# A change to a kernel

A Trainium2 kernel in Tile for eight cores. Each change is traced through the code before it is run; then its result is given, and at the end why.

## The inputs

From the reference program:

~~~python
kernel_name = 'mk_metaformer_d1_conv_nchw768_r4_2f63f2'
_drawn_inputs = setup_float32
def setup_float32(seed: int=0):
    np.random.seed(seed)
    _w = jnp.asarray
    def _rec_inputs():
        import jax
        import jax.numpy as jnp
        _gk = jax.random.key(0)
        x = -0.0002221 + 1 * jax.random.normal(jax.random.fold_in(_gk, 1), (8, 192, 16, 16), jnp.float32)
        return x
    x = _rec_inputs()
    def _L0_conv_setup():
        import jax, jax.numpy as jnp
        import numpy as np
        K = 7
        PAD = K // 2
        EPS = 1e-12
        def _offsets():
            offs = []
            offs += [(i, i) for i in range(K)]
            offs += [(i, K // 2) for i in range(K)]
            offs += [(i, K - 1 - i) for i in range(K)]
            offs += [(K // 2, i) for i in range(K)]
            return offs
        key = jax.random.key(0)
        k1, k2, k3 = jax.random.split(key, 3)
        B, C, H, W = (8, 192, 16, 16)
        OUT_C = 192
        feature = jax.random.normal(k1, (B, C, H, W), dtype=jnp.float32)
        conv_w = jax.random.normal(k2, (OUT_C, C + 4 * K), dtype=jnp.float32) * 0.02
        conv_b = jax.random.normal(k3, (OUT_C,), dtype=jnp.float32) * 0.02
        return {'feature': feature, 'conv_w': conv_w, 'conv_b': conv_b}
    _L0_conv_all = _L0_conv_setup()
    _L0_conv_in = {k: v for k, v in _L0_conv_all.items() if k in ('conv_w', 'conv_b')}
    del _L0_conv_all
    def _L0_ffn_setup():
        import jax, jax.numpy as jnp
        import numpy as np
        E = 8
        TOP_K = 2
        CAP_RATIO = 1.2
        key = jax.random.key(0)
        k1, k2, k3, k4 = jax.random.split(key, 4)
        B, L, D, H = (2, 512, 192, 512)
        x = jax.random.normal(k1, (B, L, D), dtype=jnp.float32)
        Wg = jax.random.normal(k2, (D, E), dtype=jnp.float32) * 0.02
        W1 = jax.random.normal(k3, (E, D, 2 * H), dtype=jnp.float32) * 0.02
        W2 = jax.random.normal(k4, (E, H, D), dtype=jnp.float32) * 0.02
        return {'x': x, 'Wg': Wg, 'W1': W1, 'W2': W2}
    _L0_ffn_all = _L0_ffn_setup()
    _L0_ffn_in = {k: v for k, v in _L0_ffn_all.items() if k in ('Wg', 'W1', 'W2')}
    del _L0_ffn_all
    return {'x': x, 'L0_conv_conv_w': _L0_conv_in['conv_w'], 'L0_conv_conv_b': _L0_conv_in['conv_b'], 'L0_ffn_Wg': _L0_ffn_in['Wg'], 'L0_ffn_W1': _L0_ffn_in['W1'], 'L0_ffn_W2': _L0_ffn_in['W2']}
def setup_float32(seed=0):
    import zlib
    import numpy as np
    out = dict(_drawn_inputs(seed))
    spreads = {}
    factors = {'L0_conv_conv_b': 2.894, 'L0_ffn_Wg': 5.361, 'L0_ffn_W1': 4.639, 'L0_ffn_W2': 4.642}
    for name, (base, spread) in spreads.items():
        noise = np.random.default_rng([zlib.crc32(name.encode()), seed]).standard_normal(out[name].shape)
        drawn = base * np.exp(spread * noise) if base else spread * noise
        out[name] = jnp.asarray(drawn.astype(out[name].dtype))
    for name, factor in factors.items():
        out[name] = (out[name] * factor).astype(out[name].dtype)
    return out
def setup_inputs():
    return {k: jnp.asarray(v).astype(jnp.bfloat16) for k, v in setup_float32(0).items()}
~~~

## The kernel

This version passes the check below.

~~~python
import numpy as np
import concourse.bass as bass
from concourse import mybir
from concourse.libnrt import PhysicalAddress, get_dma_mask_from_physical, logical_to_physical_core_id
F32 = mybir.dt.float32
BF16 = mybir.dt.bfloat16
U32 = mybir.dt.uint32
ALU = mybir.AluOpType
ACTF = mybir.ActivationFunctionType
POOL = mybir.EngineType.Pool
ORDERED = {mybir.EngineType.PE, mybir.EngineType.DVE, mybir.EngineType.Activation}
B, C, HW = 8, 192, 256
E, H = 8, 512
CAP = 307
PAD = 52
GROUPS = [list(range(8))]
def input_shard_spec():
    return {"x": (("core_a", "core_b", "hbm"), None, None, None)}
def offsets():
    K = 7
    o = [(i, i) for i in range(K)] + [(i, 3) for i in range(K)]
    o += [(i, K - 1 - i) for i in range(K)] + [(3, i) for i in range(K)]
    return [(r - 3, c - 3) for r, c in o]
def valid_table():
    t = np.zeros((128, 2, 28), np.float32)
    for blk in range(2):
        for p in range(128):
            h, w = divmod(blk * 128 + p, 16)
            for k, (dr, dc) in enumerate(offsets()):
                t[p, blk, k] = 0 <= h + dr < 16 and 0 <= w + dc < 16
    return t.reshape(128, 56)
def kernel(tc, ins, outs):
    nc = tc.nc
    x, out = ins["x"], outs[0]
    cw_d, cb_d = ins["L0_conv_conv_w"], ins["L0_conv_conv_b"]
    wg_d, w1_d, w2_d = ins["L0_ffn_Wg"], ins["L0_ffn_W1"], ins["L0_ffn_W2"]
    vt_d = nc.inline_tensor(valid_table(), name="valid_tab")
    with (
        tc.sbuf_pool(name="c", bufs=1) as cp,
        tc.sbuf_pool(name="wk", bufs=3) as wk,
        tc.psum_pool(name="ps", bufs=1) as ps,
        tc.manual_schedule(engines=ORDERED),
    ):
        xc = cp.tile([96, 2, 256], BF16, name="xc")
        nc.sync.dma_start(xc[:], x[0].rearrange("(j p) h w -> p j (h w)", p=96))
        cw = cp.tile([96, 2, 220], BF16, name="cw")
        nc.scalar.dma_start(cw[:], cw_d.rearrange("(j p) c -> p j c", p=96))
        wcT = cp.tile([29, 192], BF16, name="wcT")
        nc.sync.dma_start(wcT[28:29, :], cb_d.rearrange("(a c) -> a c", a=1))
        vt = cp.tile([128, 2, 28], F32, name="vt")
        nc.sync.dma_start(vt[:], vt_d[:, :].rearrange("p (b k) -> p b k", b=2))
        w1, w2 = [], []
        def load_expert(e):
            a = cp.tile([128, 3, 512], BF16, name=f"w1_{e}")
            for hlf in range(2):
                nc.sync.dma_start(a[64 * hlf:64 * hlf + 64],
                                  w1_d[e, :, 512 * hlf:512 * hlf + 512].rearrange("(j p) f -> p j f", p=64))
            b = cp.tile([128, 4, 192], BF16, name=f"w2_{e}")
            nc.sync.dma_start(b[:], w2_d[e].rearrange("(p b) d -> p b d", b=4))
            w1.append(a)
            w2.append(b)
        wg = cp.tile([128, 3, 8], BF16, name="wg")
        wgl = cp.tile([128, 2, 8], BF16, name="wgl")
        nc.gpsimd.memset(wgl[:], 0.0)
        load_expert(0)
        for hlf in range(2):
            nc.sync.dma_start(wg[64 * hlf:64 * hlf + 64], wg_d.rearrange("(j p) e -> p j e", p=64))
        nc.sync.dma_start(wgl[:, 0, :], wg_d[0:128, :])
        nc.sync.dma_start(wgl[0:64, 1, :], wg_d[128:192, :])
        for e in range(1, E):
            load_expert(e)
        warm = cp.tile([1, 1], F32, name="warm")
        nc.vector.memset(warm[:], 0.0)
        nc.scalar.activation(warm[:], warm[:], ACTF.Silu)
        shift = cp.tile([128, 384], BF16, name="shift")
        nc.vector.memset(shift[:], 1.0)
        nc.gpsimd.affine_select(shift[:], shift[:], [[-1, 384]], ALU.is_equal, 0.0, base=128, channel_multiplier=1)
        ident = shift[:, 128:256]
        cen = cp.tile([96, 96], BF16, name="cen")
        nc.vector.tensor_scalar(cen[:], ident[:96, :96], 192.0, -1.0, op0=ALU.mult, op1=ALU.add)
        neg1 = cp.tile([96, 96], BF16, name="neg1")
        nc.vector.memset(neg1[:], -1.0)
        ones = cp.tile([128, 128], BF16, name="ones")
        nc.vector.memset(ones[:], 1.0)
        mh = cp.tile([128, 4], F32, name="mh")
        nc.vector.memset(mh[:], -0.5)
        prods = cp.tile([96, 13, 2, PAD + 256], BF16, name="prods")
        nc.vector.memset(prods[:, :, :, 0:PAD], 0.0)
        nc.vector.memset(prods[:, :, :, PAD + 204:PAD + 256], 0.0)
        corrT = cp.tile([29, 256], BF16, name="corrT")
        nc.gpsimd.memset(corrT[:], 1.0)
        lo = cp.tile([128, 2, 256], BF16, name="lo")
        nc.gpsimd.memset(lo[:, :, 192:256], 0.0)
        tri = cp.tile([128, 128], BF16, name="tri")
        nc.gpsimd.memset(tri[:], 1.0)
        nc.gpsimd.affine_select(tri[:], tri[:], [[1, 128]], ALU.is_ge, 0.0, base=0, channel_multiplier=-1)
        iota8 = cp.tile([128, 8], F32, name="iota8")
        nc.gpsimd.iota(iota8[:], [[1, 8]], base=0, channel_multiplier=0, allow_small_or_imprecise_dtypes=True)
        below = cp.tile([8, 8], BF16, name="below")
        nc.gpsimd.memset(below[:], 1.0)
        nc.gpsimd.affine_select(below[:], below[:], [[1, 8]], ALU.is_gt, 0.0, base=0, channel_multiplier=-1)
        cps = ps.tile([96, 2, 256], F32, name="cps", tag="g", bufs=3)
        for j in range(2):
            for i in range(2):
                nc.tensor.matmul(cps[:, j, :], (cen if i == j else neg1)[:], xc[:, i, :], start=(i == 0), stop=(i == 1))
        X = ps.tile([128, 2, 192], F32, name="X", tag="g", bufs=3)
        for blk in range(2):
            for j in range(2):
                nc.tensor.matmul(X[:, blk, 96 * j:96 * j + 96], xc[:, j, 128 * blk:128 * blk + 128], ident[:96, :96],
                                 start=(blk + j == 0), stop=True, skip_group_check=True)
        cc_ = cp.tile([96, 2, 256], BF16, name="cc_")
        nc.scalar.mul(cc_[:, 0, :], cps[:, 0, :], 1.0 / 192)
        nc.vector.tensor_scalar(cc_[:, 1, :], cps[:, 1, :], 1.0 / 192, None, op0=ALU.mult)
        WT = cp.tile([96, 2, 192], BF16, name="WT")
        wps = ps.tile([96, 2, 192], BF16, name="wps", tag="u", bufs=2)
        for oj in range(2):
            for j in range(2):
                nc.tensor.transpose(wps[:, j, 96 * oj:96 * oj + 96], cw[:, oj, 96 * j:96 * j + 96], ident[:96, :96])
        wcps = ps.tile([28, 192], BF16, name="wcps", tag="u", bufs=2)
        for oj in range(2):
            nc.tensor.transpose(wcps[:, 96 * oj:96 * oj + 96], cw[:, oj, 192:220], ident[:96, :96])
        corr = ps.tile([128, 2, 28], F32, name="corr", tag="y0")
        R0 = ps.tile([128, 2], F32, name="R0", tag="m")
        def window(k, n0, j):
            return prods[:, k, j, PAD + n0:PAD + n0 + 128]
        nc.scalar.activation(prods[:, 12, :, PAD:PAD + 256], cps[:], ACTF.Square, scale=1.0 / 192)
        for blk in range(2):
            for j in range(2):
                nc.tensor.matmul(R0[:, blk:blk + 1], window(12, 128 * blk, j), ones[:96, 0:1],
                                 start=(j == 0), stop=(j == 1))
        nc.scalar.copy(WT[:], wps[:])
        nc.scalar.copy(wcT[0:28, :], wcps[:])
        offs = offsets()
        flat = [dr * 16 + dc for dr, dc in offs]
        half = [(o, s) for o, s in enumerate(flat) if s > 0]
        index = {dd: o for o, dd in enumerate(offs)}
        pooled = {2, 5}
        def product(k):
            o, s = half[k]
            eng = nc.gpsimd if k in pooled else nc.vector
            eng.tensor_tensor(prods[:, k, :, PAD:PAD + 256 - s], cc_[:, :, 0:256 - s], cc_[:, :, s:256], ALU.mult)
        def product_sums(k):
            o, s = half[k]
            neg = index[(-offs[o][0], -offs[o][1])]
            for blk in range(2):
                for col, n0 in ((o, 128 * blk), (neg, 128 * blk - s)):
                    for j in range(2):
                        nc.tensor.matmul(corr[:, blk, col:col + 1], window(k, n0, j), ones[:96, 0:1],
                                         start=(j == 0), stop=(j == 1))
        order = [k for k in range(12) if k not in pooled]
        product(2)
        for k in order[:3]:
            product(k)
            product_sums(k)
        pw = cp.tile([128, 2, 2], F32, name="pw")
        rq = cp.tile([128, 2, 2], F32, name="rq")
        nc.vector.tensor_scalar(pw[:, 0, :], R0[:], 1.0 / 192, 1e-6, op0=ALU.mult, op1=ALU.add)
        nc.vector.tensor_copy(pw[:, 1, :], R0[:])
        nc.gpsimd.tensor_tensor(rq[:].rearrange("p a b -> p (a b)"), pw[:].rearrange("p a b -> p (a b)"), mh[:],
                                ALU.pow)
        product(5)
        r = rq[:, 0, :]
        for k in order[3:6]:
            product(k)
            product_sums(k)
        q = cp.tile([128, 2, 1], F32, name="q")
        nc.vector.scalar_tensor_tensor(q[:, :, 0], r, 1e12, rq[:, 1, :], ALU.mult, ALU.min)
        qq = cp.tile([128, 2, 2], BF16, name="qq")
        nc.vector.tensor_copy(qq[:, 0, :], q[:, :, 0])
        nc.vector.tensor_tensor(qq[:, 1, :], q[:, :, 0], qq[:, 0, :], ALU.subtract)
        WC = ps.tile([128, 2, 192], F32, name="WC", tag="g", bufs=3)
        for blk in range(2):
            for j in range(2):
                nc.tensor.matmul(WC[:, blk, :], cc_[:, j, 128 * blk:128 * blk + 128], WT[:, j, :],
                                 start=(j == 0), stop=(j == 1))
        rwc = cp.tile([128, 2, 192], F32, name="rwc")
        for blk in range(2):
            nc.scalar.mul(rwc[:, blk, :], WC[:, blk, :], rq[:, 0, blk:blk + 1])
        qs = ps.tile([128, 28, 2, 2], F32, name="qs", tag="y1")
        for o, s in enumerate(flat):
            nc.tensor.matmul(qs[:, o], shift[:, 128 + s:256 + s], qq[:], start=True, stop=(s == 0),
                             skip_group_check=True)
            if s > 0:
                nc.tensor.matmul(qs[:, o, :, 0], shift[:, s:128 + s], qq[:, :, 1], start=False, stop=True,
                                 skip_group_check=True)
            elif s < 0:
                nc.tensor.matmul(qs[:, o, :, 1], shift[:, 256 + s:384 + s], qq[:, :, 0], start=False, stop=True,
                                 skip_group_check=True)
        for k in order[6:]:
            product(k)
            product_sums(k)
        for k in sorted(pooled):
            product_sums(k)
        qh = cp.tile([128, 2, 28], F32, name="qh")
        nc.vector.tensor_copy(qh[:], qs[:, :, 0, :].rearrange("p o b -> p b o"))
        nc.vector.tensor_tensor(qh[:], qh[:], qs[:, :, 1, :].rearrange("p o b -> p b o"), ALU.add)
        nc.vector.tensor_tensor(qh[:], qh[:], vt[:], ALU.mult)
        nc.vector.tensor_tensor(qh[:], qh[:], q[:].to_broadcast([128, 2, 28]), ALU.mult)
        for col in range(3, 28, 7):
            nc.scalar.copy(corr[:, :, col], R0[:])
        corrm = cp.tile([128, 2, 28], BF16, name="corrm")
        nc.vector.tensor_tensor(corrm[:], corr[:], qh[:], ALU.mult)
        cT = ps.tile([28, 256], BF16, name="cT", tag="m")
        for blk in range(2):
            nc.tensor.transpose(cT[:, 128 * blk:128 * blk + 128], corrm[:, blk, :], ident)
        nc.vector.tensor_copy(corrT[0:28, :], cT[:])
        for blk in range(2):
            nc.tensor.matmul(X[:, blk, :], corrT[:, 128 * blk:128 * blk + 128], wcT[:], start=False, stop=True,
                             skip_group_check=True)
        acc = cp.tile([128, 2, 192], F32, name="acc")
        st = cp.tile([128, 2, 6], F32, name="st")
        mv = cp.tile([128, 2, 2], F32, name="mv")
        r2 = cp.tile([128, 2, 1], F32, name="r2")
        nmr = cp.tile([128, 2, 1], F32, name="nmr")
        xln = cp.tile([128, 2, 192], F32, name="xln")
        hh = cp.tile([128, 2, 3, 2, 64], BF16, name="hh")
        xT = cp.tile([128, 3, 256], BF16, name="xT")
        lT = cp.tile([128, 2, 256], BF16, name="lT")
        for blk in range(2):
            nc.vector.tensor_tensor(acc[:, blk, :], X[:, blk, :], rwc[:, blk, :], ALU.add)
            nc.vector.bn_stats(st[:, blk, :], acc[:, blk, :])
            nc.vector.bn_aggr(mv[:, blk, :], st[:, blk, :])
            nc.vector.tensor_scalar(r2[:, blk, :], mv[:, blk, 1:2], 1e-5, None, op0=ALU.add)
            nc.gpsimd.tensor_tensor(r2[:, blk, :], r2[:, blk, :], mh[:, 0:1], ALU.pow)
        for blk in range(2):
            nc.vector.tensor_scalar(hh[:, blk], acc[:, blk, :].rearrange("p (j a c) -> p j a c", j=3, a=1)
                                    .to_broadcast([128, 3, 2, 64]), mv[:, blk, 0:1], r2[:, blk, :],
                                    op0=ALU.subtract, op1=ALU.mult)
            nc.vector.scalar_tensor_tensor(nmr[:, blk, :], mv[:, blk, 0:1], -1.0, r2[:, blk, :], ALU.mult, ALU.mult)
            nc.scalar.activation(xln[:, blk, :], acc[:, blk, :], ACTF.Identity, bias=nmr[:, blk, :],
                                 scale=r2[:, blk, :])
        def to_channels(blk):
            cols = slice(128 * blk, 128 * blk + 128)
            xTp = ps.tile([128, 3, 128], BF16, name="xTp", tag="u", bufs=2)
            for j in range(3):
                nc.tensor.transpose(xTp[:, j, :], hh[:, blk, j].rearrange("p a c -> p (a c)"), ident)
            nc.vector.tensor_copy(xT[:, :, cols], xTp[:])
            nc.vector.tensor_tensor(lo[:, blk, 0:192].rearrange("p (j c) -> p j c", j=3),
                                    xln[:, blk, :].rearrange("p (j c) -> p j c", j=3), hh[:, blk, :, 0, :],
                                    ALU.subtract)
            lTp = ps.tile([128, 2, 128], BF16, name="lTp", tag="m")
            for j in range(2):
                nc.tensor.transpose(lTp[:, j, :], lo[:, blk, 128 * j:128 * j + 128], ident)
            nc.scalar.copy(lT[:, :, cols], lTp[:])
        lgs = cp.tile([128, 2, 8], F32, name="lgs")
        mx = cp.tile([128, 2, 8], F32, name="mx")
        mi = cp.tile([128, 2, 8], U32, name="mi")
        mif = cp.tile([128, 2, 2, 1], F32, name="mif")
        oh = cp.tile([128, 4, 8], BF16, name="oh")
        ohv = oh[:].rearrange("p (b k) e -> p b (k e)", b=2)
        mine = cp.tile([1, 16], BF16, name="mine")
        every = cp.tile([8, 16], BF16, name="every")
        lower = cp.tile([8, 1, 128], BF16, name="lower")
        ohw = cp.tile([128, 4, 8], F32, name="ohw")
        wt = cp.tile([128, 2, 8], F32, name="wt")
        nc.vector.tensor_scalar(wg[:], wg[:], 0.5, None, op0=ALU.mult)
        def logits():
            lg = ps.tile([128, 2, 8], F32, name="lg", tag="y1")
            for blk in range(2):
                cols = slice(128 * blk, 128 * blk + 128)
                for j in range(3):
                    nc.tensor.matmul(lg[:, blk, :], xT[:, j, cols], wg[:, j, :], start=(j == 0), stop=False)
                for j in range(2):
                    nc.tensor.matmul(lg[:, blk, :], lT[:, j, cols], wgl[:, j, :], start=False, stop=(j == 1))
            return lg
        def route(lg):
            nc.vector.tensor_copy(lgs[:], lg[:])
            for blk in range(2):
                nc.vector.max(mx[:, blk, :], lgs[:, blk, :])
                nc.vector.max_index(mi[:, blk, :], mx[:, blk, :], lgs[:, blk, :])
            nc.vector.tensor_copy(mif[:].rearrange("p b k o -> p b (k o)"), mi[:, :, 0:2])
            nc.vector.tensor_tensor(oh[:], iota8[:].unsqueeze(1).to_broadcast([128, 4, 8]),
                                    mif[:].rearrange("p b k o -> p (b k) o").to_broadcast([128, 4, 8]), ALU.is_equal)
        def counts():
            cntp = ps.tile([1, 16], F32, name="cntp", tag="m")
            for blk in range(2):
                nc.tensor.matmul(cntp[:], ones[:, 0:1], ohv[:, blk, :], start=(blk == 0), stop=(blk == 1))
            nc.vector.tensor_copy(mine[:], cntp[:])
            with tc.collective(replica_groups=GROUPS, shared_outs=[every[:]], sems=1, stream="cnt") as cc:
                (recv,) = cc.sems
                inc = cc.remote_dma_broadcast_einops(every[:], mine[:], remote_sem=recv, repeat="R p f -> S (R p) f")
                cc.wait_inc(recv, inc, acquire=[every[:]])
            pid = nc.gpsimd.partition_id()
            nc.gpsimd.tensor_copy(lower[:], below[:, bass.ds(pid, 1)].unsqueeze(2).to_broadcast([8, 1, 128]))
        def route_weights():
            dd = cp.tile([128, 2, 1], F32, name="dd")
            nc.vector.tensor_tensor(dd[:], mx[:, :, 0:1], mx[:, :, 1:2], ALU.subtract)
            th = cp.tile([128, 2, 1], F32, name="th")
            nc.scalar.activation(th[:], dd[:], ACTF.Tanh, scale=0.5)
            w12 = cp.tile([128, 2, 2, 1], F32, name="w12")
            nc.vector.tensor_scalar(w12[:, :, 0, :], th[:], 0.5, 0.5, op0=ALU.mult, op1=ALU.add)
            nc.vector.tensor_scalar(w12[:, :, 1, :], th[:], -0.5, 0.5, op0=ALU.mult, op1=ALU.add)
            nc.vector.tensor_tensor(ohw[:], oh[:], w12[:].rearrange("p b k o -> p (b k) o").to_broadcast([128, 4, 8]),
                                    ALU.mult)
        def capacity():
            pos = ps.tile([128, 2, 16], F32, name="pos", tag="m")
            for blk in range(2):
                nc.tensor.matmul(pos[:, blk, :], tri[:], ohv[:, blk, :], start=True, stop=False)
                if blk:
                    nc.tensor.matmul(pos[:, blk, :], ones[:], ohv[:, 0, :], start=False, stop=False)
                nc.tensor.matmul(pos[:, blk, :], lower[:, 0, :], every[:], start=False, stop=True)
            kw = cp.tile([128, 2, 16], F32, name="kw")
            nc.vector.scalar_tensor_tensor(kw[:], pos[:], float(CAP), ohw[:].rearrange("p (b k) e -> p b (k e)", b=2),
                                           ALU.is_le, ALU.mult)
            nc.vector.tensor_tensor(wt[:], kw[:, :, 0:8], kw[:, :, 8:16], ALU.add)
        fin = cp.tile([128, 2, 192], BF16, name="fin")
        oT = [cp.tile([96, 2, 128], BF16, name=f"oT{b}") for b in range(2)]
        lands = [cp.tile([96, 8, 2, 128], BF16, name=f"land{b}") for b in range(2)]
        gu, acts = {}, {}
        ybank = {}
        def up(s):
            e, blk = s % E, s // E
            g = ps.tile([128, 4, 128], F32, name="g", tag="g", bufs=3)
            u = ps.tile([128, 4, 128], F32, name="u", tag="u", bufs=2)
            gu[s] = g, u
            for hb in range(4):
                for j in range(3):
                    for hlf, dst in ((1, u), (0, g)):
                        pp = slice(64 * hlf, 64 * hlf + 64)
                        nc.tensor.matmul(dst[:, hb, :], w1[e][pp, j, hb:512:4], xT[pp, j, 128 * blk:128 * blk + 128],
                                         start=(j == 0), stop=(j == 2), tile_position=(64 * hlf, 0))
        def gate(s):
            g, u = gu.pop(s)
            sg = wk.tile([128, 4, 128], BF16, name="sg", tag="sg", bufs=3)
            nc.scalar.activation(sg[:], u[:], ACTF.Silu)
            acts[s] = wk.tile([128, 4, 128], BF16, name="act", tag="act", bufs=4)
            nc.vector.tensor_tensor(acts[s][:], g[:], sg[:], ALU.mult)
        def down(s):
            act = acts.pop(s)
            if s < 2:
                ybank[s] = ps.tile([128, 2, 256], F32, name=f"yb{s}", tag=f"y{s}")
            y = ybank[s % 2][:, (s // 2) % 2, 0:192]
            for hb in range(4):
                nc.tensor.matmul(y, act[:, hb, :], w2[s % E][:, hb, :], start=(hb == 0), stop=(hb == 3))
        def combine(s):
            e, blk = s % E, s // E
            y = ybank[s % 2][:, (s // 2) % 2, 0:192]
            dst = fin if e == E - 1 else acc
            nc.vector.scalar_tensor_tensor(dst[:, blk, :], y, wt[:, blk, e:e + 1], acc[:, blk, :], ALU.mult, ALU.add)
        def give(blk):
            cols = slice(128 * blk, 128 * blk + 128)
            oTp = ps.tile([96, 2, 128], BF16, name="oTp", tag="m")
            for j in range(2):
                nc.tensor.transpose(oTp[:, j, :], fin[:, blk, 96 * j:96 * j + 96], ident)
            land = lands[blk]
            nc.vector.tensor_copy(oT[blk][:], oTp[:])
            with tc.collective(replica_groups=GROUPS, shared_outs=[land[:]], sems=1, stream=f"out{blk}") as cc:
                (recv,) = cc.sems
                ov = out.rearrange("b (j p) h w -> p b j (h w)", p=96)
                for arm in tc.SwitchCoreId([POOL, mybir.EngineType.SP], n=128):
                    rank = arm.logical % 8
                    root = logical_to_physical_core_id(arm.logical - rank, arm.node_id_4)
                    pa = PhysicalAddress.from_phys(root, node_id=arm.node_id_4)
                    mask = get_dma_mask_from_physical(arm.pa.phys, root)
                    if rank:
                        cc.remote_dma(land[:, rank], oT[blk][:], remote_sem=recv, pid=pa.pnc,
                                      routing_id=pa.rid, dma_engine_mask=mask)
                    else:
                        cc.wait_entry_barrier(synchronizes=[land[:]])
                        n = sum(get_dma_mask_from_physical(
                            logical_to_physical_core_id(arm.logical + k, arm.node_id_4), root).bit_count()
                            for k in range(1, 8))
                        nc.sync.dma_start(ov[:, 0, :, cols], oT[blk][:])
                        cc.wait_inc(recv, n, acquire=[land[:]])
                        nc.sync.dma_start(ov[:, 1:8, :, cols], land[:, 1:8])
        to_channels(0)
        up(0)
        to_channels(1)
        lg = logits()
        route(lg)
        up(1)
        counts()
        gate(0)
        gate(1)
        route_weights()
        steps = 2 * E
        done = 0
        for s in range(2, steps + 4, 2):
            for k in (s, s + 1):
                if k < steps:
                    up(k)
                    gate(k)
            for k in (s - 2, s - 1):
                if k < steps:
                    down(k)
            if s == 4:
                capacity()
            if s >= 4:
                last = min(s, steps)
                while done < last:
                    combine(done)
                    done += 1
                    if done == E:
                        give(0)
        give(1)
~~~

## The check

Each version is built for the chip and then run in the instruction-level simulator with its race detector on. The run must end, and the outputs must be finite and agree with the reference within bounds. A version can fail by a data race, a semaphore race, a deadlock, NaN or inf, wrong values, a read of memory that it has not written, or a refusal by the build. The simulator fills memory that was never written with NaN and refuses most reads of bytes that still belong to an earlier tile. Tile gives a tile its slot at its first write; tiles of one tag take their slots in the order in which the code first writes them, while other ready work may be reordered; a deadlock over slots is found when the kernel is built. The race detector takes semaphore waits and drains, with what follows from them, as order. Queue order serves between TensorE's matmuls and transposes, except in the row-tile case below; on another engine it does not order a compute instruction's write after an earlier compute instruction's read, whatever the distance. It also counts as data races, when nothing orders them, two engines on one PSUM bank and 32-partition quadrant, reads included; two matmuls from different row tiles of one tiling mode into one bank and quadrant; and two Pool instructions in which different Q7 cores both read or both write the same 16 partitions, the cores being counted from each operand's start partition. A wait on an engine's compute instruction covers its earlier compute instructions. Most reads of SBUF or PSUM bytes last written under another tensor's name are refused, padding included.

## Change 1, to the kernel above

~~~diff
--- before.py
+++ after.py
@@ -69,45 +69,41 @@
         nc.sync.dma_start(wgl[0:64, 1, :], wg_d[128:192, :])
         for e in range(1, E):
             load_expert(e)
-        warm = cp.tile([1, 1], F32, name="warm")
-        nc.vector.memset(warm[:], 0.0)
-        nc.scalar.activation(warm[:], warm[:], ACTF.Silu)
+        spin = cp.tile([1, 1], F32, name="spin")
+        nc.vector.memset(spin[:], 0.0)
+        nc.scalar.activation(spin[:], spin[:], ACTF.Silu)
         shift = cp.tile([128, 384], BF16, name="shift")
         nc.vector.memset(shift[:], 1.0)
         nc.gpsimd.affine_select(shift[:], shift[:], [[-1, 384]], ALU.is_equal, 0.0, base=128, channel_multiplier=1)
         ident = shift[:, 128:256]
+        prods = cp.tile([96, 13, 2, PAD + 256], BF16, name="prods")
+        nc.vector.memset(prods[:, :, :, 0:PAD], 0.0)
+        nc.gpsimd.memset(prods[:, :, :, PAD + 204:PAD + 256], 0.0)
+        neg1 = cp.tile([96, 96], BF16, name="neg1")
+        nc.vector.memset(neg1[:], -1.0)
+        ones = cp.tile([128, 256], BF16, name="ones")
+        nc.vector.memset(ones[:], 1.0)
         cen = cp.tile([96, 96], BF16, name="cen")
         nc.vector.tensor_scalar(cen[:], ident[:96, :96], 192.0, -1.0, op0=ALU.mult, op1=ALU.add)
-        neg1 = cp.tile([96, 96], BF16, name="neg1")
-        nc.vector.memset(neg1[:], -1.0)
-        ones = cp.tile([128, 128], BF16, name="ones")
-        nc.vector.memset(ones[:], 1.0)
         mh = cp.tile([128, 4], F32, name="mh")
         nc.vector.memset(mh[:], -0.5)
-        prods = cp.tile([96, 13, 2, PAD + 256], BF16, name="prods")
-        nc.vector.memset(prods[:, :, :, 0:PAD], 0.0)
-        nc.vector.memset(prods[:, :, :, PAD + 204:PAD + 256], 0.0)
         corrT = cp.tile([29, 256], BF16, name="corrT")
-        nc.gpsimd.memset(corrT[:], 1.0)
+        nc.vector.memset(corrT[:], 1.0)
         lo = cp.tile([128, 2, 256], BF16, name="lo")
         nc.gpsimd.memset(lo[:, :, 192:256], 0.0)
-        tri = cp.tile([128, 128], BF16, name="tri")
-        nc.gpsimd.memset(tri[:], 1.0)
-        nc.gpsimd.affine_select(tri[:], tri[:], [[1, 128]], ALU.is_ge, 0.0, base=0, channel_multiplier=-1)
         iota8 = cp.tile([128, 8], F32, name="iota8")
         nc.gpsimd.iota(iota8[:], [[1, 8]], base=0, channel_multiplier=0, allow_small_or_imprecise_dtypes=True)
         below = cp.tile([8, 8], BF16, name="below")
         nc.gpsimd.memset(below[:], 1.0)
         nc.gpsimd.affine_select(below[:], below[:], [[1, 8]], ALU.is_gt, 0.0, base=0, channel_multiplier=-1)
+        def spin_pe(n, tag):
+            idle = ps.tile([128, 256], F32, name="idle", tag=tag, bufs=2 if tag == "u" else 1)
+            for _ in range(n):
+                nc.tensor.matmul(idle[:], ones[:, 0:128], ones[:], start=True, stop=True)
         cps = ps.tile([96, 2, 256], F32, name="cps", tag="g", bufs=3)
         for j in range(2):
             for i in range(2):
                 nc.tensor.matmul(cps[:, j, :], (cen if i == j else neg1)[:], xc[:, i, :], start=(i == 0), stop=(i == 1))
-        X = ps.tile([128, 2, 192], F32, name="X", tag="g", bufs=3)
-        for blk in range(2):
-            for j in range(2):
-                nc.tensor.matmul(X[:, blk, 96 * j:96 * j + 96], xc[:, j, 128 * blk:128 * blk + 128], ident[:96, :96],
-                                 start=(blk + j == 0), stop=True, skip_group_check=True)
         cc_ = cp.tile([96, 2, 256], BF16, name="cc_")
         nc.scalar.mul(cc_[:, 0, :], cps[:, 0, :], 1.0 / 192)
         nc.vector.tensor_scalar(cc_[:, 1, :], cps[:, 1, :], 1.0 / 192, None, op0=ALU.mult)
@@ -119,22 +115,30 @@
         wcps = ps.tile([28, 192], BF16, name="wcps", tag="u", bufs=2)
         for oj in range(2):
             nc.tensor.transpose(wcps[:, 96 * oj:96 * oj + 96], cw[:, oj, 192:220], ident[:96, :96])
+        X = ps.tile([128, 2, 192], F32, name="X", tag="g", bufs=3)
+        for blk in range(2):
+            for j in range(2):
+                nc.tensor.matmul(X[:, blk, 96 * j:96 * j + 96], xc[:, j, 128 * blk:128 * blk + 128], ident[:96, :96],
+                                 start=(blk + j == 0), stop=True, skip_group_check=True)
         corr = ps.tile([128, 2, 28], F32, name="corr", tag="y0")
-        R0 = ps.tile([128, 2], F32, name="R0", tag="m")
+        R0 = ps.tile([128, 4], F32, name="R0", tag="m")
         def window(k, n0, j):
             return prods[:, k, j, PAD + n0:PAD + n0 + 128]
         nc.scalar.activation(prods[:, 12, :, PAD:PAD + 256], cps[:], ACTF.Square, scale=1.0 / 192)
         for blk in range(2):
             for j in range(2):
+                nc.tensor.matmul(R0[:, 2 + blk:3 + blk], xc[:, j, 128 * blk:128 * blk + 128], ones[:96, 0:1],
+                                 start=(j == 0), stop=(j == 1))
+        for blk in range(2):
+            for j in range(2):
                 nc.tensor.matmul(R0[:, blk:blk + 1], window(12, 128 * blk, j), ones[:96, 0:1],
                                  start=(j == 0), stop=(j == 1))
         nc.scalar.copy(WT[:], wps[:])
-        nc.scalar.copy(wcT[0:28, :], wcps[:])
         offs = offsets()
         flat = [dr * 16 + dc for dr, dc in offs]
         half = [(o, s) for o, s in enumerate(flat) if s > 0]
         index = {dd: o for o, dd in enumerate(offs)}
-        pooled = {2, 5}
+        pooled = [2, 5]
         def product(k):
             o, s = half[k]
             eng = nc.gpsimd if k in pooled else nc.vector
@@ -148,34 +152,57 @@
                         nc.tensor.matmul(corr[:, blk, col:col + 1], window(k, n0, j), ones[:96, 0:1],
                                          start=(j == 0), stop=(j == 1))
         order = [k for k in range(12) if k not in pooled]
-        product(2)
+        product(pooled[0])
         for k in order[:3]:
             product(k)
-            product_sums(k)
         pw = cp.tile([128, 2, 2], F32, name="pw")
         rq = cp.tile([128, 2, 2], F32, name="rq")
-        nc.vector.tensor_scalar(pw[:, 0, :], R0[:], 1.0 / 192, 1e-6, op0=ALU.mult, op1=ALU.add)
-        nc.vector.tensor_copy(pw[:, 1, :], R0[:])
+        nc.vector.tensor_scalar(pw[:, 0, :], R0[:, 0:2], 1.0 / 192, 1e-6, op0=ALU.mult, op1=ALU.add)
+        nc.vector.tensor_copy(pw[:, 1, :], R0[:, 0:2])
         nc.gpsimd.tensor_tensor(rq[:].rearrange("p a b -> p (a b)"), pw[:].rearrange("p a b -> p (a b)"), mh[:],
                                 ALU.pow)
-        product(5)
+        nm = cp.tile([128, 2], F32, name="nm")
+        nc.vector.tensor_scalar(nm[:], R0[:, 2:4], -1.0 / 192, None, op0=ALU.mult)
+        product(pooled[1])
+        for k in order[3:8]:
+            product(k)
         r = rq[:, 0, :]
-        for k in order[3:6]:
-            product(k)
-            product_sums(k)
         q = cp.tile([128, 2, 1], F32, name="q")
         nc.vector.scalar_tensor_tensor(q[:, :, 0], r, 1e12, rq[:, 1, :], ALU.mult, ALU.min)
+        nrm = cp.tile([128, 2], F32, name="nrm")
+        nc.vector.tensor_tensor(nrm[:], r, nm[:], ALU.mult)
         qq = cp.tile([128, 2, 2], BF16, name="qq")
         nc.vector.tensor_copy(qq[:, 0, :], q[:, :, 0])
         nc.vector.tensor_tensor(qq[:, 1, :], q[:, :, 0], qq[:, 0, :], ALU.subtract)
-        WC = ps.tile([128, 2, 192], F32, name="WC", tag="g", bufs=3)
-        for blk in range(2):
-            for j in range(2):
-                nc.tensor.matmul(WC[:, blk, :], cc_[:, j, 128 * blk:128 * blk + 128], WT[:, j, :],
+        for k in order[8:]:
+            product(k)
+        for blk in range(2):
+            for j in range(2):
+                nc.tensor.matmul(corr[:, blk, 3:28:7], window(12, 128 * blk, j), ones[:96, 0:4],
                                  start=(j == 0), stop=(j == 1))
-        rwc = cp.tile([128, 2, 192], F32, name="rwc")
-        for blk in range(2):
-            nc.scalar.mul(rwc[:, blk, :], WC[:, blk, :], rq[:, 0, blk:blk + 1])
+        product_sums(order[0])
+        product_sums(order[1])
+        wsp = ps.tile([128, 192], F32, name="wsp", tag="u", bufs=2)
+        for j in range(2):
+            nc.tensor.matmul(wsp[:], ones[:96, 0:128], WT[:, j, :], start=(j == 0), stop=(j == 1))
+        product_sums(order[2])
+        WX = ps.tile([128, 2, 192], F32, name="WX", tag="g", bufs=3)
+        for blk in range(2):
+            for j in range(2):
+                nc.tensor.matmul(WX[:, blk, :], xc[:, j, 128 * blk:128 * blk + 128], WT[:, j, :],
+                                 start=(j == 0), stop=(j == 1))
+            product_sums(order[3 + blk])
+        ws = cp.tile([128, 192], F32, name="ws")
+        nc.scalar.copy(ws[:], wsp[:])
+        nc.scalar.copy(wcT[0:28, :], wcps[:])
+        rwx = cp.tile([128, 2, 192], F32, name="rwx")
+        rws = cp.tile([128, 2, 192], F32, name="rws")
+        for blk in range(2):
+            nc.scalar.mul(rwx[:, blk, :], WX[:, blk, :], rq[:, 0, blk:blk + 1])
+            nc.scalar.mul(rws[:, blk, :], ws[:], nrm[:, blk:blk + 1])
+            nc.gpsimd.tensor_tensor(rwx[:, blk, :], rwx[:, blk, :], rws[:, blk, :], ALU.add)
+        for k in order[5:8] + pooled[:1]:
+            product_sums(k)
         qs = ps.tile([128, 28, 2, 2], F32, name="qs", tag="y1")
         for o, s in enumerate(flat):
             nc.tensor.matmul(qs[:, o], shift[:, 128 + s:256 + s], qq[:], start=True, stop=(s == 0),
@@ -186,62 +213,67 @@
             elif s < 0:
                 nc.tensor.matmul(qs[:, o, :, 1], shift[:, 256 + s:384 + s], qq[:, :, 0], start=False, stop=True,
                                  skip_group_check=True)
-        for k in order[6:]:
-            product(k)
+        for k in order[8:] + pooled[1:]:
             product_sums(k)
-        for k in sorted(pooled):
-            product_sums(k)
+        spin_pe(5, "u")
+        qv = cp.tile([128, 2, 28], F32, name="qv")
+        nc.vector.tensor_tensor(qv[:], vt[:], q[:].to_broadcast([128, 2, 28]), ALU.mult)
         qh = cp.tile([128, 2, 28], F32, name="qh")
         nc.vector.tensor_copy(qh[:], qs[:, :, 0, :].rearrange("p o b -> p b o"))
         nc.vector.tensor_tensor(qh[:], qh[:], qs[:, :, 1, :].rearrange("p o b -> p b o"), ALU.add)
-        nc.vector.tensor_tensor(qh[:], qh[:], vt[:], ALU.mult)
-        nc.vector.tensor_tensor(qh[:], qh[:], q[:].to_broadcast([128, 2, 28]), ALU.mult)
-        for col in range(3, 28, 7):
-            nc.scalar.copy(corr[:, :, col], R0[:])
+        nc.vector.tensor_tensor(qh[:], qh[:], qv[:], ALU.mult)
         corrm = cp.tile([128, 2, 28], BF16, name="corrm")
         nc.vector.tensor_tensor(corrm[:], corr[:], qh[:], ALU.mult)
         cT = ps.tile([28, 256], BF16, name="cT", tag="m")
         for blk in range(2):
             nc.tensor.transpose(cT[:, 128 * blk:128 * blk + 128], corrm[:, blk, :], ident)
         nc.vector.tensor_copy(corrT[0:28, :], cT[:])
+        spin_pe(2, "u")
         for blk in range(2):
             nc.tensor.matmul(X[:, blk, :], corrT[:, 128 * blk:128 * blk + 128], wcT[:], start=False, stop=True,
                              skip_group_check=True)
+        spin_pe(12, "u")
         acc = cp.tile([128, 2, 192], F32, name="acc")
         st = cp.tile([128, 2, 6], F32, name="st")
         mv = cp.tile([128, 2, 2], F32, name="mv")
         r2 = cp.tile([128, 2, 1], F32, name="r2")
         nmr = cp.tile([128, 2, 1], F32, name="nmr")
         xln = cp.tile([128, 2, 192], F32, name="xln")
-        hh = cp.tile([128, 2, 3, 2, 64], BF16, name="hh")
+        hh = cp.tile([128, 2, 192], BF16, name="hh")
         xT = cp.tile([128, 3, 256], BF16, name="xT")
         lT = cp.tile([128, 2, 256], BF16, name="lT")
         for blk in range(2):
-            nc.vector.tensor_tensor(acc[:, blk, :], X[:, blk, :], rwc[:, blk, :], ALU.add)
+            nc.vector.tensor_tensor(acc[:, blk, :], X[:, blk, :], rwx[:, blk, :], ALU.add)
+        for blk in range(2):
             nc.vector.bn_stats(st[:, blk, :], acc[:, blk, :])
+        for blk in range(2):
             nc.vector.bn_aggr(mv[:, blk, :], st[:, blk, :])
             nc.vector.tensor_scalar(r2[:, blk, :], mv[:, blk, 1:2], 1e-5, None, op0=ALU.add)
             nc.gpsimd.tensor_tensor(r2[:, blk, :], r2[:, blk, :], mh[:, 0:1], ALU.pow)
-        for blk in range(2):
-            nc.vector.tensor_scalar(hh[:, blk], acc[:, blk, :].rearrange("p (j a c) -> p j a c", j=3, a=1)
-                                    .to_broadcast([128, 3, 2, 64]), mv[:, blk, 0:1], r2[:, blk, :],
+        def normalize(blk):
+            nc.vector.tensor_scalar(hh[:, blk, :], acc[:, blk, :], mv[:, blk, 0:1], r2[:, blk, :],
                                     op0=ALU.subtract, op1=ALU.mult)
             nc.vector.scalar_tensor_tensor(nmr[:, blk, :], mv[:, blk, 0:1], -1.0, r2[:, blk, :], ALU.mult, ALU.mult)
+        def to_channels(blk):
+            cols = slice(128 * blk, 128 * blk + 128)
+            xTp = ps.tile([64, 3, 128], BF16, name="xTp", tag="u", bufs=2)
+            for j in range(3):
+                nc.tensor.transpose(xTp[:, j, :], hh[:, blk, 64 * j:64 * j + 64], ident)
+            nc.vector.tensor_copy(xT[0:64, :, cols], xTp[:])
+            nc.scalar.copy(xT[64:128, :, cols], xTp[:])
+        def low_parts(blk):
             nc.scalar.activation(xln[:, blk, :], acc[:, blk, :], ACTF.Identity, bias=nmr[:, blk, :],
                                  scale=r2[:, blk, :])
-        def to_channels(blk):
+            nc.vector.tensor_tensor(lo[:, blk, 0:192], xln[:, blk, :], hh[:, blk, :], ALU.subtract)
+        def low_to_channels(blk):
             cols = slice(128 * blk, 128 * blk + 128)
-            xTp = ps.tile([128, 3, 128], BF16, name="xTp", tag="u", bufs=2)
-            for j in range(3):
-                nc.tensor.transpose(xTp[:, j, :], hh[:, blk, j].rearrange("p a c -> p (a c)"), ident)
-            nc.vector.tensor_copy(xT[:, :, cols], xTp[:])
-            nc.vector.tensor_tensor(lo[:, blk, 0:192].rearrange("p (j c) -> p j c", j=3),
-                                    xln[:, blk, :].rearrange("p (j c) -> p j c", j=3), hh[:, blk, :, 0, :],
-                                    ALU.subtract)
-            lTp = ps.tile([128, 2, 128], BF16, name="lTp", tag="m")
+            lTp = ps.tile([128, 2, 128], BF16, name="lTp", tag="y1" if blk else "m")
             for j in range(2):
                 nc.tensor.transpose(lTp[:, j, :], lo[:, blk, 128 * j:128 * j + 128], ident)
             nc.scalar.copy(lT[:, :, cols], lTp[:])
+        tri = cp.tile([128, 128], BF16, name="tri")
+        nc.gpsimd.memset(tri[:], 1.0)
+        nc.gpsimd.affine_select(tri[:], tri[:], [[1, 128]], ALU.is_ge, 0.0, base=0, channel_multiplier=-1)
         lgs = cp.tile([128, 2, 8], F32, name="lgs")
         mx = cp.tile([128, 2, 8], F32, name="mx")
         mi = cp.tile([128, 2, 8], U32, name="mi")
@@ -306,25 +338,29 @@
         fin = cp.tile([128, 2, 192], BF16, name="fin")
         oT = [cp.tile([96, 2, 128], BF16, name=f"oT{b}") for b in range(2)]
         lands = [cp.tile([96, 8, 2, 128], BF16, name=f"land{b}") for b in range(2)]
-        gu, acts = {}, {}
+        ups, acts = {}, {}
         ybank = {}
-        def up(s):
+        def up(s, parts=1):
             e, blk = s % E, s // E
-            g = ps.tile([128, 4, 128], F32, name="g", tag="g", bufs=3)
-            u = ps.tile([128, 4, 128], F32, name="u", tag="u", bufs=2)
-            gu[s] = g, u
-            for hb in range(4):
-                for j in range(3):
-                    for hlf, dst in ((1, u), (0, g)):
-                        pp = slice(64 * hlf, 64 * hlf + 64)
-                        nc.tensor.matmul(dst[:, hb, :], w1[e][pp, j, hb:512:4], xT[pp, j, 128 * blk:128 * blk + 128],
-                                         start=(j == 0), stop=(j == 2), tile_position=(64 * hlf, 0))
+            n = 4 // parts
+            ups[s] = []
+            for part in range(parts):
+                g = ps.tile([128, n, 128], F32, name="g", tag="g", bufs=3)
+                u = ps.tile([128, n, 128], F32, name="u", tag="u", bufs=2)
+                ups[s].append((part * n, n, g, u))
+                for i in range(n):
+                    for j in range(3):
+                        for hlf, dst in ((1, u), (0, g)):
+                            pp = slice(64 * hlf, 64 * hlf + 64)
+                            nc.tensor.matmul(dst[:, i, :], w1[e][pp, j, part * n + i:512:4],
+                                             xT[pp, j, 128 * blk:128 * blk + 128],
+                                             start=(j == 0), stop=(j == 2), tile_position=(64 * hlf, 0))
         def gate(s):
-            g, u = gu.pop(s)
-            sg = wk.tile([128, 4, 128], BF16, name="sg", tag="sg", bufs=3)
-            nc.scalar.activation(sg[:], u[:], ACTF.Silu)
             acts[s] = wk.tile([128, 4, 128], BF16, name="act", tag="act", bufs=4)
-            nc.vector.tensor_tensor(acts[s][:], g[:], sg[:], ALU.mult)
+            for h0, n, g, u in ups.pop(s):
+                sg = wk.tile([128, n, 128], BF16, name="sg", tag="sg", bufs=3)
+                nc.scalar.activation(sg[:], u[:], ACTF.Silu)
+                nc.vector.tensor_tensor(acts[s][:, h0:h0 + n, :], g[:], sg[:], ALU.mult)
         def down(s):
             act = acts.pop(s)
             if s < 2:
@@ -363,9 +399,15 @@
                         nc.sync.dma_start(ov[:, 0, :, cols], oT[blk][:])
                         cc.wait_inc(recv, n, acquire=[land[:]])
                         nc.sync.dma_start(ov[:, 1:8, :, cols], land[:, 1:8])
+        normalize(0)
         to_channels(0)
+        normalize(1)
+        low_parts(0)
         up(0)
         to_channels(1)
+        low_parts(1)
+        low_to_channels(0)
+        low_to_channels(1)
         lg = logits()
         route(lg)
         up(1)
@@ -374,22 +416,34 @@
         gate(1)
         route_weights()
         steps = 2 * E
-        done = 0
-        for s in range(2, steps + 4, 2):
+        for s in range(2, steps - 2, 2):
+            if s == 6:
+                combine(0)
+                combine(1)
             for k in (s, s + 1):
-                if k < steps:
-                    up(k)
-                    gate(k)
-            for k in (s - 2, s - 1):
-                if k < steps:
-                    down(k)
+                up(k)
+                if s >= 6:
+                    combine(k - 4)
+                gate(k)
+            down(s - 2)
+            down(s - 1)
             if s == 4:
                 capacity()
-            if s >= 4:
-                last = min(s, steps)
-                while done < last:
-                    combine(done)
-                    done += 1
-                    if done == E:
-                        give(0)
+            if s == E + 4:
+                give(0)
+        s = steps - 2
+        up(s)
+        combine(s - 4)
+        gate(s)
+        down(s - 2)
+        down(s - 1)
+        up(s + 1, parts=2)
+        combine(s - 3)
+        combine(s - 2)
+        combine(s - 1)
+        gate(s + 1)
+        down(s)
+        down(s + 1)
+        combine(s)
+        combine(s + 1)
         give(1)
~~~

### Trace

1. The hunks in order.
   - Setup: `warm` becomes `spin`; `ones` widens to [128,256]; the `prods` tail memset moves to Pool and the `corrT` memset to DVE; `tri` moves down; `spin_pe` is new.
   - `X` is written later, still second in tag "g". `R0` becomes [128,4] in "m". The `wcT` copy moves down.
   - `WC`/`rwc` become `wsp` ("u"), `WX` ("g"), `ws`, `rwx`, `rws`, `nm`, `nrm`. Columns 3,10,17,24 of `corr` come from PE.
   - `qv` is split out and three `spin_pe` calls are added.
   - `hh` becomes [128,2,192]; `xTp` becomes [64,3,128], copied by two engines; `lTp` alternates between "m" and "y1".
   - `up` takes `parts`, `gate` loops over parts, and the driver loop is rewritten around `combine`.

2. Setup. Is every byte of `prods` that a window reads written? The largest shift is 3*16+3 = 51, so the product ends at PAD+205 and the memset starts at PAD+204. The lowest start is PAD-51 = 1, inside the zeroed 0:52. Slot 12 is written fully by `ACTF.Square`. The DVE and Pool memsets are disjoint, and Tile orders the later overlapping product writes through its tracked dependencies. Pool operands all start at partition 0, so each core keeps its own 16 partitions.

3. `R0` holds four column groups in one bank. The order is column 2 (j=0 start, j=1), column 3, column 0, column 1. Each `start` clears the bank's bits, yet every earlier group has closed, and the Trainium skill's PSUM page says bits are cleared, not data. `pw` reads 0:2 and `nm` reads 2:4, all written.

4. `corr`: does `corr[:, blk, 3:28:7]` match its moving operand? Its columns are 3,10,17,24, four of them, against `ones[:96, 0:4]`. Those are the (0,0) offsets, and window 12 holds the squares, so the value equals the former copy of `R0`. The strided columns are fp32. The sums then cover order[0..2], order[3] and order[4] inside the `WX` loop, order[5:8]+[2], and order[8:]+[5]: all twelve k. With `neg` that gives 24 columns, and with these four, 28. Products are issued for pooled[0], order[:3], pooled[1], order[3:8] and order[8:], each before its sums.

5. Algebra of the replacement. Formerly the term was r·Σ(x−mean)W. Now `rwx` = r·ΣxW, `nm` = −Σx/192, `nrm` = r·`nm`, and `wsp` has ΣW on every row through `ones[:96, 0:128]`. The sum `rwx + rws` is r(ΣxW − mean·ΣW), the same value with less bf16 rounding. The Pool add has three SBUF fp32 operands, so Pool does not touch PSUM.

6. Tag "u", two slots. First writes are `wps`, `wcps`, `wsp`, idle, idle, idle, `xTp`(0), u(0), `xTp`(1), u(1). `wsp` needs the `wps` slot, freed by the `WT` copy, which precedes it on ACT. ACT then runs `ws` and the `wcT` copy. Does either depend on an idle tile? `ws` needs `wsp`, and `wcT` needs `wcps`; both are already issued on PE before `spin_pe(5, "u")`. There is no cycle. `idle` has no reader and frees after its own matmuls.

7. Could an idle bank be reused across row tiles without order? u(0) may take an idle slot, and its matmuls use row tile 64 while idle uses the full array. `up(0)` first needs `xT`, copied from `xTp`(0), whose transposes come after the idle matmuls on PE; a wait covering a compute instruction covers the engine's earlier compute instructions. Ordered.

8. Tag "g": `cps`, `X`, `WX` fill three slots; g(0) follows `cps`, whose readers are Square and `cc_`. g(1) can take WX's slot after the `rwx` muls. `X` still gets `start` only on its first matmul, so the correction adds onto set bits.

9. `corrT` row 28 stays 1.0 from the DVE memset, and 0:28 is copied over it. `wcT[0:28]` is copied on ACT, before the X correction matmul reads it. `qv` needs `vt` and `q`; the product order changes only rounding. The one PSUM input rule for VectorE holds in `qh` and `corrm`.

10. `xTp`: three transposes of [128,64] give [64,128] each. DVE copies to `xT[0:64]`, ACT to `xT[64:128]`. Suspicion: both engines read one bank and quadrants 0 and 1. Tile serializes any same-bank pair of engines within a tensor, so reads against reads are ordered too. ACT takes input at partition 0 and output at 64; input and output each have their own start, both quadrant starts, 64 partitions wide. Channel 64j+p lands at [p,j] and [64+p,j], which matches `w1` and the halved `wg`.

11. `lo` is flat channels 0:192, with 192:256 zeroed on Pool. `wgl` matches that. `lTp`(0) in "m" follows `cT`; `lTp`(1) in "y1" follows `qs`, then `lg`, then `yb1`. `logits()` needs both `lT` copies anyway, so `lg` waits for nothing later. `normalize`(blk) precedes `to_channels`(blk), and `nmr` precedes `low_parts`.

12. The driver. The risk is a `down(s)` traced before `combine(s-4)`, since y half is (s//2)%2 of bank s%2.
    - s=2: gates 2,3; down 0,1. s=4: gates 4,5; down 2,3; `capacity()` writes `wt`.
    - s=6: combine 0,1; 2; 3; down 4,5, which reuse half 0 after 0,1.
    - s=8: combine 4,5; down 6,7 reuse half 1 after 2,3.
    - s=10: combine 6,7; down 8,9. s=12: combine 8,9; down 10,11; `give(0)`, with `fin[:,0]` written by combine 7 at s=10.
    - Tail: combine 10; down 12,13 over half 0 (8,9 done); combine 11,12,13; down 14,15 over half 1 (10,11 done); combine 14,15; `give(1)`.
    
    All sixteen appear once, in order per block. A `start` for one half clears bits under the finished other half, but not its data.

13. Tags "act" and "sg". Before gates s, s+1 two acts are live, so four at the peak, equal to bufs=4; the tail peaks at three. With parts=2: n=2, w1 columns 0,1 then 2,3, `acts` slices 0:2 and 2:4. u(15b) takes u(14)'s slot, released by `gate(14)`, already traced. g(15a) and g(15b) have slots freed by gates 12 and 13. On DVE, `combine(k-4)` ahead of `gate(k)` waits on `down(k-4)`, earlier on PE. Nothing blocks.

14. `tri` is written on Pool before `capacity()` reads it. The collective code inside `give` and `counts` keeps its lines; `oTp` in "m" follows `pos`. PSUM stays at 3+2+1+1+1 = 8 banks, and SBUF growth is small.

15. Weighing: no fault was found. The riskiest new access is the DVE and ACT pair reading `xTp`, closed by Tile's same-bank serialization; next is y-half reuse, closed by `combine(s - 6)` standing before `down(s - 2)`. The version is expected to pass, with small doubt over the partition-shifted ACT copy and rounding at the routing.

Verdict before the run: it passes the check (chance of passing: 88 in 100).

### Result

The version was refused by the build.

~~~text
AssertionError: matmul output partition dimension mismatch: expected 256 (lhsT free dimension), but got 128
~~~

## Trying a fix

The message names a matmul whose lhsT has a free dimension of 256 while its output has 128 partitions. The change widens `ones` from [128, 128] to [128, 256], so that `spin_pe` can stream 256 columns. In `capacity()` the line `nc.tensor.matmul(pos[:, blk, :], ones[:], ohv[:, 0, :], ...)`, reached for blk 1, still passes the whole tile as the stationary operand. Its 256 columns ask for 256 output partitions, and `pos` has 128. A repair has to give this matmul 128 columns of ones. Slicing there keeps the wide tile that `idle[:]` needs. The other matmuls are sound: `spin_pe` slices its stationary operand and moves all 256 columns into [128, 256], `wsp` takes 0:128, and `counts()` and the sums take one or four columns.

~~~diff
--- before.py
+++ after.py
@@ -330,5 +330,5 @@
                 nc.tensor.matmul(pos[:, blk, :], tri[:], ohv[:, blk, :], start=True, stop=False)
                 if blk:
-                    nc.tensor.matmul(pos[:, blk, :], ones[:], ohv[:, 0, :], start=False, stop=False)
+                    nc.tensor.matmul(pos[:, blk, :], ones[:, 0:128], ohv[:, 0, :], start=False, stop=False)
                 nc.tensor.matmul(pos[:, blk, :], lower[:, 0, :], every[:], start=False, stop=True)
             kw = cp.tile([128, 2, 16], F32, name="kw")
~~~

The stationary operand becomes [128, 128], as before the change, so the output shape matches and each row of `pos` for block 1 still gains the counts of block 0. No tile, slot or count changes. What remains is a fault that the refused build hid: slot order in tags "u" and "y1", the two engines reading `xTp`, or routing moved by rounding. Recounting slots and y halves shows no cycle, so a pass is likely. Chance of passing: 88 in 100.

The patched version passed the check.

The pass confirms that the slice gives the matmul a legal shape, and that the rest of the change, built here for the first time, passes with it. The patch cures the fault for the check, gives up no part of the change, and adds no order. The printed code shows no second place to mend. The patched version was not run on a chip, and no hunk is proven alone.

## Why change 1 failed

A matmul computes `lhsT.T @ rhs`, so the free width of lhsT sets the number of output partitions. The Trainium skill's page TensorE: Matmul & The Clock Gate gives the product; the message gives the equality check. Before the change the bare `ones[:]` was sound as lhsT only because the tile was as wide as `pos` is tall. In `spin_pe` it is sound because there it is the moving operand.

On a chip. The build refuses this version, so no program exists and nothing reaches a chip.

The trace in hindsight. Step 1 noted "`ones` widens to [128,256]", and no later step followed that shape to each user. Step 4 checked `ones[:96, 0:4]` and step 5 `ones[:96, 0:128]`, both in changed lines. Steps 12 and 14 name `capacity()` without opening its matmuls, where the unchanged line stood.

Step 15's "no fault was found" is false, and the verdict of a pass rests on it. The slot counts of steps 8 and 13 hold. The live acts after `gate(14)` are 12, 13 and 14, and after `down(12)`, `down(13)` and `gate(15)` they are 14 and 15, so the tail peaks at three. In tag "g", g(0), g(1) and g(2) follow `cps`, `WX` and `X`; g(14) takes the slot freed by gate 11, which leaves those of gates 12 and 13 to g(15a) and g(15b).

To carry over. When a change alters the shape of a shared constant tile, find every use of it in the whole kernel, unchanged lines included, and recompute each bare `[:]` operand: as lhsT its free width must equal the output's partition count, and as rhs its free width must equal the output's.
